# A change to a kernel

A Trainium2 kernel in raw Bass. Each change is traced through the code before it is run; then its result is given, and at the end why.

## The inputs

The reference program's inputs, by name, type and shape:

~~~text
x: float32 [4, 256, 256]
ctx_2048: float32 [4, 64, 256]
mask_BxS2_ik0: int32 [4, 64]
mask_Bx1xSxS2_ff0: float32 [4, 1, 256, 64]
mask_BxS2_bf1: bool [4, 64]
L0_xattn_q_w: float32 [256, 256]
L0_xattn_q_b: float32 [256]
L0_xattn_kv_w: float32 [256, 512]
L0_xattn_kv_b: float32 [512]
L0_xattn_out_w: float32 [256, 256]
L0_xattn_out_b: float32 [256]
L0_xattn_postnorm_w: float32 [256]
L0_xattn_mlp_w1: float32 [256, 1024]
L0_xattn_mlp_b1: float32 [1024]
L0_xattn_mlp_w2: float32 [1024, 256]
L0_xattn_mlp_b2: float32 [256]
L1_xattn_Wq: float32 [256, 256]
L1_xattn_bq: float32 [256]
L1_xattn_Wk: float32 [256, 64]
L1_xattn_bk: float32 [64]
L1_xattn_Wv: float32 [256, 64]
L1_xattn_bv: float32 [64]
L1_xattn_Wo: float32 [256, 256]
L1_xattn_bo: float32 [256]
L1_xattn_gamma: float32 [256]
L1_xattn_beta: float32 [256]
L2_xattn_ln1_scale: float32 [256]
L2_xattn_ln1_offset: float32 [256]
L2_xattn_wq1: float32 [256, 2048]
L2_xattn_bq1: float32 [2048]
L2_xattn_wk1: float32 [256, 2048]
L2_xattn_bk1: float32 [2048]
L2_xattn_wv1: float32 [256, 2048]
L2_xattn_bv1: float32 [2048]
L2_xattn_wo1: float32 [2048, 256]
L2_xattn_bo1: float32 [256]
L2_xattn_bias_k1: float32 [1, 1, 16, 128]
L2_xattn_bias_v1: float32 [1, 1, 16, 128]
L2_xattn_ln2_scale: float32 [256]
L2_xattn_ln2_offset: float32 [256]
L2_xattn_wq2: float32 [256, 2048]
L2_xattn_bq2: float32 [2048]
L2_xattn_wk2: float32 [256, 2048]
L2_xattn_bk2: float32 [2048]
L2_xattn_wv2: float32 [256, 2048]
L2_xattn_bv2: float32 [2048]
L2_xattn_wo2: float32 [2048, 256]
L2_xattn_bo2: float32 [256]
L2_xattn_bias_k2: float32 [1, 1, 16, 128]
L2_xattn_bias_v2: float32 [1, 1, 16, 128]
L2_xattn_ln_mlp_scale: float32 [256]
L2_xattn_ln_mlp_offset: float32 [256]
L2_xattn_w_fc1: float32 [256, 1024]
L2_xattn_b_fc1: float32 [1024]
L2_xattn_w_fc2: float32 [1024, 256]
L2_xattn_b_fc2: float32 [256]
L3_xattn_ln1_w: float32 [256]
L3_xattn_ln1_b: float32 [256]
L3_xattn_q_w: float32 [256, 256]
L3_xattn_q_b: float32 [256]
L3_xattn_k_w: float32 [256, 256]
L3_xattn_k_b: float32 [256]
L3_xattn_v_w: float32 [256, 256]
L3_xattn_v_b: float32 [256]
L3_xattn_cproj_w: float32 [256, 256]
L3_xattn_cproj_b: float32 [256]
L3_xattn_ln2_w: float32 [256]
L3_xattn_ln2_b: float32 [256]
L3_xattn_fc_w: float32 [256, 1024]
L3_xattn_fc_b: float32 [1024]
L3_xattn_proj_w: float32 [1024, 256]
L3_xattn_proj_b: float32 [256]
~~~

## The kernel

This version passes the check below. Parts that the changes do not touch are left out, as marked.

~~~python
from contextlib import ExitStack
import concourse.bass as bass
from concourse import mybir
P = 128
B, S, D, T = 4, 256, 256, 64
NQ = B * S // P
NC = D // P
F = 4 * D
NF = F // P
H0 = 16
H2, DH2 = 16, 128
NK2 = B * T + 1
# ... lines 13 to 19 left out
GROUP = 4
DIRECT = 4
# ... lines 22 to 28 stand in the diff
ACT = mybir.ActivationFunctionType
AX = mybir.AxisListType.X
# ... lines 31 to 45 left out
ROWS = ["L0_out_b", "L0_mlp_b2", "L1_bo", "L1_gamma", "L1_beta", "L2_bo1", "L2_bo2", "L2_b_fc2",
        "L3_cproj_b", "L3_proj_b"]
def column_table():
    at, n = {}, 0
# ... lines 50 to 52 left out
        at[name] = (n, k)
# ... lines 54 to 57 left out
        self.filled, self.drained = filled, drained
# ... lines 59 to 61 left out
        self.tiles = {}
    def take(self, key, drains=1, among=(0, 1, 2)):
        s = next(x for x in self.order if x in among)
        before = self.owed[s]
# ... lines 66 to 69 left out
        self.tiles[key] = (s, self.uses[s], self.owed[s])
        return s, before
    def slot(self, key):
        return self.tiles[key][0]
    def full(self, key):
        s, n, _ = self.tiles[key]
        return self.filled[s], n
    def empty(self, key):
        s, _, n = self.tiles[key]
        return self.drained[s], n
def build(nc, t, out):
    ctx = ExitStack()
    with ctx:
        def sb(name, shape, dt=F32):
            return ctx.enter_context(nc.sbuf_tensor(name, shape, dt))
        def sem(name):
            return ctx.enter_context(nc.semaphore(name))
        wide_ps = ctx.enter_context(nc.psum_tensor("wide_ps", [P, 3, 1024], F32))
        narrow_ps = ctx.enter_context(nc.psum_tensor("narrow_ps", [P, 2, 512], F32))
        wide = Ring([sem(f"wide{i}_filled") for i in range(3)], [sem(f"wide{i}_drained") for i in range(3)])
        narrow = Ring([sem(f"narrow{i}_filled") for i in range(2)], [sem(f"narrow{i}_drained") for i in range(2)])
# ... lines 91 to 97 left out
        rows = sb("rows", [P, len(ROWS), D])
        mask1 = sb("mask1", [P, NQ, T])
        mask3 = sb("mask3", [P, B, T])
        xB = sb("xB", [P, NQ, D])
        xn = sb("xn", [P, NQ, D])
        ctxT = sb("ctxT", [P, NC, B * T])
        ctxD = sb("ctxD", [P, NC, B, 2, T])
# ... lines 105 to 118 left out
        wkrep = sb("wkrep", [P, NC, NC, P])
        bvhot = sb("bvhot", [P, H2, 32])
# ... lines 121 to 126 stand in the diff
                return twins.enter_context(nc.sbuf_tensor(name, shape, F32R))
            xq_r = twin("xq_r", [P, 4112])
            actT_r = twin("actT_r", [P, NC, B * S])
            wstream_r = twin("wstream_r", [P, 8192])
# ... lines 131 to 139 stand in the diff
        probs = sb("probs", [P, 2, 1024])
        scoresflat = scoresb[:].rearrange("p a n -> p (a n)")
        heads = [headbuf[:, 0:HEAD], headbuf[:, HEAD:2 * HEAD],
                 scoresflat[:, 1024:1024 + HEAD], scoresflat[:, 1024 + HEAD:1024 + 2 * HEAD]]
        mask0i = probs[32:33, 0, 0:B * T].bitcast(I32)
        mask3i = headbuf[:, 640:640 + B * T // 4].bitcast(U8)
        xparts = [xq_r[:, 0:2048].rearrange("p (c n) -> p c n", c=NC), actT_r]
        with ExitStack() as first:
            def sb0(name, shape, dt=F32R):
                return first.enter_context(nc.sbuf_tensor(name, shape, dt))
# ... lines 150 to 156 left out
            vctx0 = [vpad_mem[:, 1024 + 256 * b:1280 + 256 * b] for b in range(B)]
            keysum = sb0("keysum0", [P, 4, 2, S], F32)
# ... lines 159 to 165 stand in the diff
        ctx_exp = [wsmall[:, i * 512:(i + 1) * 512] for i in range(4)]
        qscratch = nc.dram_tensor("qscratch", (GROUPS0, QK_ROWS, 8, S), F32).ap()
        kscratch = nc.dram_tensor("kscratch", (GROUPS0, QK_ROWS, 8, KEYS0), F32).ap()
        w0 = wstream
# ... lines 170 to 191 stand in the diff
        out_w1 = wsmall[:, 768:1280].rearrange("p (c n) -> p c n", c=NC)
        vpad1 = region[:, 0:2048].rearrange("p (b r n) -> p b r n", b=B, r=16)
# ... lines 194 to 199 left out
        def kv_weights(a, h):
            g, o = 4 * a + h // GROUP, h % GROUP * P
            at = [w[:, g % 2 * 4096 + 1024:g % 2 * 4096 + 3072].rearrange("p (m c n) -> p m c n", m=2, c=NC)[:, :, :, o:o + P]
                  for w in (wstream, wstream_r)]
            high = probs_r[:, h % 2, 0:512].rearrange("p (m c n) -> p m c n", m=2, c=NC)
            return at[0], high, at[1]
        w3 = [wsmall[:, i * 512:(i + 1) * 512].rearrange("p (c n) -> p c n", c=NC) for i in range(4)]
# ... lines 207 to 213 stand in the diff
        link_pool = sem("pool_step")
# ... lines 215 to 225 left out
        xn_ready = sem("xn_ready")
        x2_ready = sem("x2_ready")
        x_split = sem("mlp_input_split")
        w_high = sem("mlp_weights_high")
        w_split = sem("mlp_weights_split")
        hidden_split = sem("hidden_split")
# ... lines 232 to 239 left out
        prob_ready = sem("probs_normalized")
# ... lines 241 to 247 left out
        def column(name, i=0):
            r = colrow[name][0] + i
            return col[:, r // P, r % P:r % P + 1]
# ... lines 251 to 256 left out
        base = {}
        probcount = [0]
        shiftcount = [0]
        at = 0
# ... lines 261 to 332 left out
        def done3(step):
            return step - 3 if 0 <= step - 3 < NQ else None
        qoff = lambda q: slice(q * P, (q + 1) * P)
# ... lines 336 to 343 left out
        def _(pe):
            mm = nc.tensor.matmul
            def take_wide(key, drains=1, among=(0, 1, 2)):
                s, before = wide.take(key, drains, among)
                if before:
                    pe.wait_ge(wide.drained[s], before)
                return wide_ps[:, s, :], wide.filled[s]
            def take_narrow(key, drains=1, among=(0, 1)):
                s, before = narrow.take(key, drains, among)
                if before:
                    pe.wait_ge(narrow.drained[s], before)
                return narrow_ps[:, s, :], narrow.filled[s]
            def turn(key, src, ready=None, drains=1, halves=(0, 1), among=(0, 1, 2)):
                for half in halves:
                    ps, filled = take_wide((key, half), drains, among)
                    for j in range(4):
# ... lines 360 to 362 left out
                        for c in range(NC):
                            m = nc.tensor.transpose(ps[:, c * 512 + j * P:c * 512 + (j + 1) * P],
                                                    src[:, q, c * P:(c + 1) * P], ident[:])
# ... lines 366 to 439 stand in the diff
                m.then_inc(filled, 1)
# ... lines 441 to 447 left out
            def keys_small(layer, wk):
                ps, filled = take_wide(("k", layer), 2)
                for c in range(NC):
                    for kc in range(NC):
                        m = mm(ps[:, c * 256:(c + 1) * 256], wk(kc, c), ctxT[:, kc, :], start=kc == 0, stop=kc == NC - 1)
                m.then_inc(filled, 1)
# ... lines 454 to 525 left out
                tiles = [take_quarter(("S", step, i)) for i in range(2)]
# ... lines 527 to 603 left out
            for s in range(2):
                pe.wait_ge(quarter.drained[s], quarter.owed[s])
            pe.wait_ge(load["cols"], 16)
            def small_keys1():
                pe.wait_ge(wk_ready, 2)
                keys_small(1, lambda kc, c: wkrep[:, kc, c, :])
# ... lines 610 to 619 stand in the diff
                ps, filled = take_wide(("S", base["1"] + i), among=SCORES)
# ... lines 621 to 720 left out
            def attend2(a):
# ... lines 722 to 724 left out
                for step in range(-3, NQ + 1):
# ... lines 726 to 736 left out
                    if step >= 1:
# ... lines 738 to 748 left out
                        mm(ps[:, 0:D], probsbT[:, u % 2, :], vwb[:, :], start=False, stop=True).then_inc(filled, 1)
# ... lines 750 to 754 left out
            attend2(1)
# ... lines 756 to 774 stand in the diff
                pe.wait_ge(*wide.empty(("T", u)))
                if q == 0:
                    pe.wait_ge(*wide.empty(("v", 3)))
                for c in range(NC):
                    for j in range(4):
# ... lines 780 to 797 stand in the diff
                return dst, src.rearrange("(c p) n -> p c n", p=P)
# ... lines 799 to 802 left out
            sp.dma_start(*halves(q_w0, t["L0_xattn_q_w"])).then_inc(load["q_w0"], 16)
# ... lines 804 to 854 left out
            for g in range(8):
# ... lines 856 to 869 left out
                if g == 3:
                    sp.wait_ge(*narrow.full(("proj", 1, NQ - 1)))
                    for w, key in zip(w3, ("q_w", "k_w", "v_w", "cproj_w")):
                        sp.dma_start(*halves(w, t["L3_xattn_" + key])).then_inc(load["w3"], 16)
# ... lines 874 to 882 stand in the diff
            sp.wait_ge(stored, 16 * NQ)
        @block.scalar
        def _(act):
            act.dma_start(mask0i, t["mask_BxS2_ik0"].rearrange("(a b) k -> a (b k)", a=1)).then_inc(load["mask0"], 16)
            act.dma_start(ctxT[:], t["ctxT"].rearrange("(c p) n -> p c n", p=P)).then_inc(load["ctxT"], 16)
            act.dma_start(col[:].rearrange("p a n -> p (a n)"), t["cols"]).then_inc(load["cols"], 16)
            def evac(dst, src, ring, key, **kw):
                nc.scalar.activation(dst, src, ACT.Identity, **kw).then_inc(ring.drained[ring.slot(key)], 1)
            def turned(key, dst):
# ... lines 892 to 895 left out
            def norm_turned(k, w, b, halves=(0, 1)):
                for half in halves:
                    key = (("ln", k), half)
                    act.wait_ge(*wide.full(key))
                    for c in range(NC):
                        kw = {"scale": column(w, c)}
                        if b:
# ... lines 903 to 935 stand in the diff
                act.wait_ge(*wide.full(key))
                evac(probsT[:, u % 2, :], wide_ps[:, wide.slot(key), :], wide, key)
# ... lines 938 to 994 left out
            def keys_small(layer, kb):
                key = ("k", layer)
                act.wait_ge(*wide.full(key))
                for c in range(NC):
                    evac(kT2[:, c, :], wide_ps[:, wide.slot(key), c * 256:(c + 1) * 256], wide, key, bias=column(kb, c))
# ... lines 1000 to 1008 left out
            for step in range(STEPS0):
                exp0(step)
                for job in side0(step):
                    side0_copy(job)
# ... lines 1013 to 1021 stand in the diff
                    attended(1, *units1[step - 2], "L1_bv")
# ... lines 1023 to 1034 left out
            def weights_high(a, h):
# ... lines 1036 to 1038 left out
                loaded, high, _ = kv_weights(a, h)
# ... lines 1040 to 1061 left out
            def attend2(a):
                u0 = base["2a" if a == 0 else "2b"]
                for step in range(-2, NQ):
# ... lines 1065 to 1068 left out
                    if a == 1 and 2 <= step < 6:
                        if step == 2:
                            act.wait_ge(load["mlp2"], 32)
                            act.wait_ge(*wide.full(("VW", 1, 7)))
                        mlp_high(nc.scalar.copy, 1, step - 2).then_inc(w_high, 1)
            precompute2(0)
            attend2(0)
            precompute2(1)
# ... lines 1077 to 1102 stand in the diff
            chain = [0]
            def link(ins):
                chain[0] += 1
                ins.then_inc(link_dve, 1)
                dve.wait_ge(link_dve, chain[0])
            def stat(k, q):
                src, eps = NORMS[k]
# ... lines 1110 to 1115 left out
            def norm(k, q):
                src, _ = NORMS[k]
# ... lines 1118 to 1124 left out
            NORMS = [(xB, 1e-6), (xA, 1e-6), (xB, 1e-5), (xB, 1e-5), (xB, 1e-5), (xB, 1e-5), (xB, 1e-5)]
# ... lines 1126 to 1133 left out
            def add_residual(key, dst, q, n):
                dve.wait_ge(*narrow.full(key))
                dve.wait_ge(row_added, n * NQ + q + 1)
                v.tensor_tensor(dst[:, q, :], narrow_ps[:, narrow.slot(key), 0:D], dst[:, q, :], ALU.add
                                ).then_inc(narrow.drained[narrow.slot(key)], 1)
            def weights_low(n, chunk):
                dve.wait_ge(w_high, 4 * n + chunk + 1)
                mlp_low(v, n, chunk).then_inc(w_split, 1)
            def x_parts(n, half, ready):
                for key in ready:
                    dve.wait_ge(*key)
                cols = slice(half * 512, (half + 1) * 512)
                v.tensor_copy(xparts[0][:, :, cols], actT[:, :, cols]).then_inc(x_split, 1)
# ... lines 1147 to 1168 stand in the diff
                key = ("S", u)
                dve.wait_ge(*wide.full(key))
                if u >= 2:
                    dve.wait_ge(prob_ready, probcount[u - 2])
# ... lines 1173 to 1184 left out
            def middle(u, n_scores):
                dve.wait_ge(exp_done, shiftcount[u + 1])
                s3 = scoresb[:, u % 3, 0:16 * n_scores].rearrange("p (h k) -> p h k", h=16)
                first = DIRECT if n_scores == T else 0
                link(v.tensor_reduce(sums[:, u % 3, first:], s3[:, first:], AX, ALU.add))
                v.reciprocal(rcp[:, u % 3, :], sums[:, u % 3, :]).then_inc(rcp_ready, 1)
# ... lines 1191 to 1266 left out
            for step in (STEPS0 - 2, STEPS0 - 1):
                for i in range(2):
                    dve.wait_ge(*quarter.empty(("S", step, i)))
                dve.wait_ge(*narrow.full(("ao", 0, *group0(GROUPS0 - 2))))
# ... lines 1271 to 1273 left out
            def last_projections0(fp):
                if fp < 2:
# ... lines 1276 to 1282 stand in the diff
                dve.wait_ge(kv_high, a * H2 + h + 1)
                loaded, high, low = kv_weights(a, h)
                for m in range(2):
                    ins = v.tensor_tensor(low[:, m], loaded[:, m], high[:, m].bitcast(F32), ALU.subtract)
# ... lines 1287 to 1383 left out
            for b in range(B):
                for i in range(2):
                    dst = diagonal(region, 12288 + b * 256 + 16 * i, [(P, NC), (32, 4), (1, 16)])
# ... lines 1387 to 1406 stand in the diff
            chain = [0]
            def link(ins):
                chain[0] += 1
                ins.then_inc(link_pool, 1)
                pool.wait_ge(link_pool, chain[0])
# ... lines 1412 to 1417 left out
            def add_row(q, dst, src, name):
                g.tensor_tensor(dst[:, q, :], src[:, q, :], row(name), ALU.add).then_inc(row_added, 1)
            def rstd_of(k, q):
                pool.wait_ge(stat_ready, k * NQ + q + 1)
                g.tensor_tensor(rstd[:, q:q + 1], veps[:, q:q + 1], mhalf[:], ALU.pow).then_inc(rstd_ready, 1)
            def stream_norm(k, q, before, name):
                if q is not None:
                    rstd_of(k, q)
                if before is not None and name:
                    pool.wait_ge(xn_ready, k * NQ + before + 1)
                    add_row(before, xB, xB, name)
            def shift(u, n_scores):
                pool.wait_ge(max_ready, u + 1)
                s3 = scoresb[:, u % 3, 0:16 * n_scores].rearrange("p (h k) -> p h k", h=16)
                first = DIRECT if n_scores == T else 0
                g.tensor_tensor(s3[:, first:], s3[:, first:],
                                mx[:, u % 3, first:].unsqueeze(2).broadcast_to([P, 16 - first, n_scores]), ALU.subtract
                                ).then_inc(shifted, 1)
# ... lines 1436 to 1506 left out
            def attend(first, n, n_scores, k, done, name):
                for step in range(-2, n + 4):
                    if 0 <= step < n:
                        normalize(first + step, n_scores)
                    if step + 2 < n:
                        shift(first + step + 2, n_scores)
                    stream_norm(k, done(step), done(step - 1), name)
            attend(base["1"], len(units1), T, 1, done1, None)
            for q in range(NQ):
                pool.wait_ge(xn_ready, NQ + q + 1)
                link(g.tensor_tensor(xn[:, q, :], xn[:, q, :], row("L1_gamma"), ALU.mult))
                g.tensor_tensor(xB[:, q, :], xn[:, q, :], row("L1_beta"), ALU.add).then_inc(x2_ready, 1)
# ... lines 1519 to 1521 left out
            attend(base["2b"], NQ, 65, 4, done2, "L2_b_fc2")
# ... lines 1523 to 1536 stand in the diff
    values["xT"], values["ctxT"] = tokens.T, context.T
# ... lines 1538 to 1548 left out
    cols = np.zeros((P, 3 * P), np.float32)
    for name, (at, k) in column_table().items():
# ... lines 1551 to 1565 left out
~~~

## The check

Each version is built for the chip and then run in the instruction-level simulator with its race detector on. The run must end, and the outputs must be finite and agree with the reference within bounds. A version can fail by a data race, a semaphore race, a deadlock, NaN or inf, wrong values, a read of memory that it has not written, or a refusal by the build. The simulator fills memory that was never written with NaN and refuses most reads of bytes that still belong to an earlier tile. The race detector takes semaphore waits and drains, with what follows from them, as order. Queue order serves between TensorE's matmuls and transposes, except in the row-tile case below; on another engine it does not order a compute instruction's write after an earlier compute instruction's read, whatever the distance. It also counts as data races, when nothing orders them, two engines on one PSUM bank and 32-partition quadrant, reads included; two matmuls from different row tiles of one tiling mode into one bank and quadrant; and two Pool instructions in which different Q7 cores both read or both write the same 16 partitions, the cores being counted from each operand's start partition. A wait on an engine's compute instruction covers its earlier compute instructions. Most reads of SBUF or PSUM bytes last written under another tensor's name are refused, padding included.

## Change 1, to the kernel above

~~~diff
--- before.py
+++ after.py
@@ -22,7 +22,8 @@
 TURN_AT = ((10, 14), (4, 6))
 NEG0 = -(2.0 ** 100)
 NEG3 = -3.4028234663852886e38
-TURN_UP = (2, 1, 1)
+TURN_UP = (2, 1)
+W1X = 13312
 SCORES, TURNS = (0, 1), (2,)
 ATTENDED, SIDE = (0,), (1,)
 ALU = mybir.AluOpType
@@ -121,6 +122,7 @@
         vwb = sb("vwb", [P, D])
         HEAD = 528
         headbuf = sb("headbuf", [P, 2 * HEAD])
+        gelu = sb("gelu", [P, 3, 1024])
         kT2 = headbuf[:, 0:NC * B * T].rearrange("p (c n) -> p c n", c=NC)
         with ExitStack() as twins:
             def twin(name, shape):
@@ -131,9 +133,12 @@
             scoresb_r = twin("scoresb_r", [P, 3, 16 * 65])
             probs_r = twin("probs_r", [P, 2, 1024])
             hidden = twin("hidden", [P, 2, NF, 512])
+            twin("behind_hidden", [P, W1X - 2 * NF * 512])
+            w1x_r = twin("w1x_r", [P, 4096])
         xq = sb("xq", [P, 4112])
         xA = xq[:, 2064:4112].rearrange("p (q d) -> p q d", q=NQ)
         qT = xq[:, 0:2048].rearrange("p (c n) -> p c n", c=NC)
+        qT3 = xq[:, 2064:4112].rearrange("p (c n) -> p c n", c=NC)
         actT = sb("actT", [P, NC, B * S])
         wstream = sb("wstream", [P, 8192])
         scoresb = sb("scoresb", [P, 3, 16 * 65])
@@ -159,7 +164,7 @@
             denominv = sb0("denominv0", [P, S], F32)
             ones0 = sb0("ones0", [P, 3, 32], F32)
             vbias0 = sb0("vbias0", [P, D], F32)
-        region = sb("region", [P, 16416])
+        region = sb("region", [P, W1X + 4096])
         maskrow0 = maxrow[32:33, 0, :].bitcast(F32)
         pair_exp = ([scoresb[:, i, 0:1024] for i in range(3)] + [probs[:, i, :] for i in range(2)]
                     + [probsT[:, i, :] for i in range(2)])
@@ -170,22 +175,22 @@
         q_w0 = w0[:, 0:512].rearrange("p (c n) -> p c n", c=NC)
         kv_w0 = w0[:, 512:1536].rearrange("p (c two n) -> p c two n", c=NC, two=2)
         out_w0 = w0[:, 1536:2048].rearrange("p (c n) -> p c n", c=NC)
-        MLP_LOW = [(2048, 4096), (0, 2048), (0, 2048)]
-        MLP_HIGH = [(6144, 0), (4096, 6144), (4096, 6144)]
+        MLP_AT = [[(2048, 6144), (4096, 0)], [(0, 4096), (2048, 6144)], [(0, 2048), (0, 4096)]]
+        def mlp_area(n, which):
+            low, high = MLP_AT[n][which]
+            if (n, which) == (2, 0):
+                return region[:, W1X + low:W1X + low + 2048], w1x_r[:, high:high + 2048], w1x_r[:, low:low + 2048]
+            return wstream[:, low:low + 2048], wstream_r[:, high:high + 2048], wstream_r[:, low:low + 2048]
         def mlp_load(n, which):
-            return wstream[:, MLP_LOW[n][which]:MLP_LOW[n][which] + 2048].rearrange("p (c n) -> p c n", c=(NC, NF)[which])
+            return mlp_area(n, which)[0].rearrange("p (c n) -> p c n", c=(NC, NF)[which])
         def mlp_parts(n, which):
-            return [wstream_r[:, at[n][which]:at[n][which] + 2048].rearrange("p (c n) -> p c n", c=(NC, NF)[which])
-                    for at in (MLP_HIGH, MLP_LOW)]
+            return [part.rearrange("p (c n) -> p c n", c=(NC, NF)[which]) for part in mlp_area(n, which)[1:]]
         def mlp_high(copy, n, chunk):
-            which, o = chunk // 2, chunk % 2 * 1024
-            high, low = MLP_HIGH[n][which] + o, MLP_LOW[n][which] + o
-            return copy(wstream_r[:, high:high + 1024], wstream[:, low:low + 1024])
+            raw, high, _ = (part[:, chunk % 2 * 1024:chunk % 2 * 1024 + 1024] for part in mlp_area(n, chunk // 2))
+            return copy(high, raw)
         def mlp_low(engine, n, chunk):
-            which, o = chunk // 2, chunk % 2 * 1024
-            high, low = MLP_HIGH[n][which] + o, MLP_LOW[n][which] + o
-            return engine.tensor_tensor(wstream_r[:, low:low + 1024], wstream[:, low:low + 1024],
-                                        wstream_r[:, high:high + 1024].bitcast(F32), ALU.subtract)
+            raw, high, low = (part[:, chunk % 2 * 1024:chunk % 2 * 1024 + 1024] for part in mlp_area(n, chunk // 2))
+            return engine.tensor_tensor(low, raw, high.bitcast(F32), ALU.subtract)
         q_w1 = wsmall[:, 0:512].rearrange("p (c n) -> p c n", c=NC)
         k_w1 = wsmall[:, 512:640].rearrange("p (c n) -> p c n", c=NC)
         v_w1 = wsmall[:, 640:768].rearrange("p (c n) -> p c n", c=NC)
@@ -207,7 +212,7 @@
         kbd3 = region[:, 8192:12288].rearrange("p (c b h k) -> p c b h k", c=NC, b=B, h=8)
         vpad3 = region[:, 12288:13312].rearrange("p (b r n) -> p b r n", b=B, r=8)
         load = {k: sem("loaded_" + k) for k in
-                ("x", "xT0", "xT1", "ctxT", "ctxD", "cols", "rows", "xTrest", "mask0", "masks", "v_b0", "q_w0", "k_w0", "v_w0", "out_w0", "mlp0", "w1", "w3", "mlp2", "mlp3")}
+                ("x", "xT0", "xT1", "ctxT", "ctxD", "cols", "rows", "xTrest", "mask0", "masks", "v_b0", "q_w0", "k_w0", "v_w0", "out_w0", "mlp0", "w1", "w3", "mlp2", "mlp3_up", "mlp3_down")}
         ring_loaded = [sem("ring0_loaded"), sem("ring1_loaded")]
         consts = sem("consts_ready")
         link_dve = sem("dve_step")
@@ -366,74 +371,82 @@
                     m.then_inc(filled, 1)
             def norm_turn(k, halves=(0, 1), among=(0, 1, 2)):
                 turn(("ln", k), xn, lambda q: pe.wait_ge(xn_ready, k * NQ + q + 1), 2, halves, among)
-            def queries(layer, w, src_key):
+            def queries1(w, src_key):
                 for c in range(NC):
-                    ps, filled = take_wide(("q", layer, c))
+                    ps, filled = take_wide(("q", 1, c))
                     for half in range(2):
                         pe.wait_ge(*wide.empty((src_key, half)))
                         for kc in range(NC):
                             m = mm(ps[:, half * 512:(half + 1) * 512], w[:, kc, c * P:(c + 1) * P],
                                    actT[:, kc, half * 512:(half + 1) * 512], start=kc == 0, stop=kc == NC - 1)
                     m.then_inc(filled, 1)
+            def queries3(half):
+                ps, filled = take_wide(("q", 3, half), 2)
+                pe.wait_ge(*wide.empty((("ln", 5), half)))
+                for c in range(NC):
+                    for kc in range(NC):
+                        m = mm(ps[:, c * 512:(c + 1) * 512], w3[0][:, kc, c * P:(c + 1) * P],
+                               actT[:, kc, half * 512:(half + 1) * 512], start=kc == 0, stop=kc == NC - 1)
+                m.then_inc(filled, 1)
             PARTS = ((0, 0), (1, 0), (0, 1))
-            def mlp(n, k, between=None, late=None):
-                w1, w2 = mlp_parts(n, 0), mlp_parts(n, 1)
-                def up(half, fp):
-                    ps, filled = take_wide(("up", n, half, fp), 2)
-                    pe.wait_ge(x_split, 2 * (2 * n + half) + 1)
-                    if half == 0 and fp == 0:
-                        pe.wait_ge(w_split, 4 * n + 2)
-                    for j in range(2):
-                        f = 2 * fp + j
-                        for kc in range(NC):
-                            for i, (pw, px) in enumerate(PARTS):
-                                if fp == 0 and j == 0 and kc == 0 and px == 1:
-                                    pe.wait_ge(x_split, 2 * (2 * n + half) + 2)
-                                m = mm(ps[:, j * 512:(j + 1) * 512], w1[pw][:, kc, f * P:(f + 1) * P],
-                                       xparts[px][:, kc, half * 512:(half + 1) * 512],
-                                       start=kc == 0 and i == 0, stop=kc == NC - 1 and i == 2)
-                    m.then_inc(filled, 1)
-                def down(q):
-                    tiles = []
-                    if q == 0:
-                        pe.wait_ge(w_split, 4 * n + 4)
-                    for fs in (range(NF - 2), range(NF - 2, NF)):
-                        for i in range(2):
-                            if 0 in fs:
-                                tiles.append(take_narrow(("down", n, q + i)))
-                            ps, filled = tiles[i]
-                            for f in fs:
-                                if q % 4 == 0 and f % 2 == 0 and i == 0:
-                                    pe.wait_ge(hidden_split, 8 * n + 4 * (q // 4) + f // 2 + 1)
-                                for part, (pw, ph) in enumerate(PARTS):
-                                    m = mm(ps[:, 0:D], hidden[:, ph, f, qoff((q + i) % 4)], w2[pw][:, f, :],
-                                           start=f == 0 and part == 0, stop=f == NF - 1 and part == 2)
-                            if NF - 1 in fs:
-                                m.then_inc(filled, 1)
+            def up(n, half, fp):
+                w1 = mlp_parts(n, 0)
+                ps, filled = take_wide(("up", n, half, fp), 2)
+                pe.wait_ge(x_split, 2 * (2 * n + half) + 1)
+                if half == 0 and fp == 0:
+                    pe.wait_ge(w_split, 4 * n + 2)
+                for j in range(2):
+                    f = 2 * fp + j
+                    for kc in range(NC):
+                        for i, (pw, px) in enumerate(PARTS):
+                            if fp == 0 and j == 0 and kc == 0 and px == 1:
+                                pe.wait_ge(x_split, 2 * (2 * n + half) + 2)
+                            m = mm(ps[:, j * 512:(j + 1) * 512], w1[pw][:, kc, f * P:(f + 1) * P],
+                                   xparts[px][:, kc, half * 512:(half + 1) * 512],
+                                   start=kc == 0 and i == 0, stop=kc == NC - 1 and i == 2)
+                m.then_inc(filled, 1)
+            def down(n, q):
+                w2 = mlp_parts(n, 1)
+                tiles = []
+                if q == 0:
+                    pe.wait_ge(w_split, 4 * n + 4)
+                for fs in (range(NF - 2), range(NF - 2, NF)):
+                    for i in range(2):
+                        if 0 in fs:
+                            tiles.append(take_narrow(("down", n, q + i)))
+                        ps, filled = tiles[i]
+                        for f in fs:
+                            if q % 4 == 0 and f % 2 == 0 and i == 0:
+                                pe.wait_ge(hidden_split, 8 * n + 4 * (q // 4) + f // 2 + 1)
+                            for part, (pw, ph) in enumerate(PARTS):
+                                m = mm(ps[:, 0:D], hidden[:, ph, f, qoff((q + i) % 4)], w2[pw][:, f, :],
+                                       start=f == 0 and part == 0, stop=f == NF - 1 and part == 2)
+                        if NF - 1 in fs:
+                            m.then_inc(filled, 1)
+            def mlp0(between, late):
                 for fp in range(NF // 2):
-                    up(0, fp)
-                    if fp == 0 and late:
+                    up(0, 0, fp)
+                    if fp == 0:
                         late()
-                    if fp == TURN_UP[n]:
-                        norm_turn(k, (1,))
-                up(1, 0)
+                    if fp == TURN_UP[0]:
+                        norm_turn(0, (1,))
+                up(0, 1, 0)
                 for q in range(0, NQ // 2, 2):
-                    down(q)
-                if between:
-                    between()
+                    down(0, q)
+                between()
                 for fp in range(1, NF // 2):
-                    up(1, fp)
+                    up(0, 1, fp)
                 for q in range(NQ // 2, NQ, 2):
-                    down(q)
-            def project(layer, q, w, aokeys):
+                    down(0, q)
+            def project(layer, q, w, aokeys, qT=qT):
                 ps, filled = take_narrow(("proj", layer, q))
                 for key in aokeys:
                     pe.wait_ge(*narrow.empty(key))
                 for c in range(NC):
                     m = mm(ps[:, 0:D], qT[:, c, qoff(q)], w[:, c, :], start=c == 0, stop=c == NC - 1)
                 m.then_inc(filled, 1)
-            def turn_probs(u):
-                ps, filled = take_wide(("T", u), among=TURNS)
+            def turn_probs(u, among=TURNS):
+                ps, filled = take_wide(("T", u), among=among)
                 pe.wait_ge(prob_ready, probcount[u + 1])
                 for j in range(8):
                     m = nc.tensor.transpose(ps[:, j * P:(j + 1) * P], probs[:, u % 2, j * P:(j + 1) * P], ident[:])
@@ -610,10 +623,10 @@
             def last_projections0():
                 side_product0(("proj", NQ - 2), SIDE)
                 side_product0(("proj", NQ - 1), SIDE)
-            mlp(0, 0, small_keys1, last_projections0)
+            mlp0(small_keys1, last_projections0)
             turn("x1T", xA, lambda q: pe.wait_ge(*narrow.empty(("down", 0, q))))
             pe.wait_ge(load["w1"], 16 * 4)
-            queries(1, q_w1, "x1T")
+            queries1(q_w1, "x1T")
             values_small(1, v_w1, 64)
             def scores1(i):
                 q, c = units1[i]
@@ -756,19 +769,18 @@
             pe.wait_ge(load["w3"], 64)
             keys_small(3, lambda kc, c: w3[1][:, kc, c * P:(c + 1) * P])
             values_small(3, w3[2], 256)
-            mlp(1, 4)
-            norm_turn(5)
-            queries(3, w3[0], ("ln", 5))
             def scores3(q):
-                ps, filled = take_wide(("S", base["3"] + q), among=SCORES)
+                ps, filled = take_wide(("S", base["3"] + q))
                 if q == 0:
-                    pe.wait_ge(*wide.empty(("q", 3, 0)))
-                    pe.wait_ge(*wide.empty(("q", 3, 1)))
                     pe.wait_ge(kbd_ready, 4)
+                if q % 4 == 0:
+                    pe.wait_ge(*wide.empty(("q", 3, q // 4)))
                 for c in range(NC):
-                    m = mm(ps[:, c * 512:(c + 1) * 512], qT[:, c, qoff(q)], kbd3[:, c, q // 2, :, :],
+                    m = mm(ps[:, c * 512:(c + 1) * 512], qT3[:, c, qoff(q)], kbd3[:, c, q // 2, :, :],
                            start=True, stop=True)
                 m.then_inc(filled, 1)
+            def turn_probs3(q):
+                turn_probs(base["3"] + q, (0, 1, 2))
             def values3(q):
                 u = base["3"] + q
                 ps, filled = take_narrow(("ao", 3, q), 2)
@@ -780,18 +792,69 @@
                         m = mm(ps[32 * j:32 * j + 32, c * P:(c + 1) * P], vpad3[:, q // 2, 4 * c + j, :],
                                probsT[:, u % 2, (4 * c + j) * P:(4 * c + j + 1) * P], start=True, stop=True)
                 m.then_inc(filled, 1)
-            for step in range(-3, NQ + 2):
-                if step + 3 < NQ:
-                    scores3(step + 3)
-                if 0 <= step < NQ:
-                    turn_probs(base["3"] + step)
-                if 0 <= step - 1 < NQ:
-                    values3(step - 1)
-                if step >= 2:
-                    project(4, step - 2, w3[3], [("ao", 3, step - 2)])
-                if step == NQ:
-                    norm_turn(6, (0,), SCORES)
-            mlp(2, 6)
+            def project3(q):
+                project(4, q, w3[3], [("ao", 3, q)], qT3)
+            up(1, 0, 0)
+            up(1, 0, 1)
+            norm_turn(4, (1,))
+            up(1, 0, 2)
+            up(1, 0, 3)
+            up(1, 1, 0)
+            down(1, 0)
+            down(1, 2)
+            up(1, 1, 1)
+            up(1, 1, 2)
+            norm_turn(5, (0,))
+            up(1, 1, 3)
+            queries3(0)
+            scores3(0)
+            scores3(1)
+            down(1, 4)
+            scores3(2)
+            turn_probs3(0)
+            scores3(3)
+            turn_probs3(1)
+            values3(0)
+            down(1, 6)
+            project3(0)
+            turn_probs3(2)
+            values3(1)
+            project3(1)
+            turn_probs3(3)
+            values3(2)
+            norm_turn(5, (1,))
+            project3(2)
+            values3(3)
+            queries3(1)
+            project3(3)
+            scores3(4)
+            scores3(5)
+            norm_turn(6, (0,))
+            scores3(6)
+            up(2, 0, 0)
+            turn_probs3(4)
+            up(2, 0, 1)
+            turn_probs3(5)
+            values3(4)
+            up(2, 0, 2)
+            project3(4)
+            values3(5)
+            scores3(7)
+            up(2, 0, 3)
+            turn_probs3(6)
+            project3(5)
+            values3(6)
+            down(2, 0)
+            turn_probs3(7)
+            project3(6)
+            values3(7)
+            project3(7)
+            down(2, 2)
+            norm_turn(6, (1,))
+            for fp in range(NF // 2):
+                up(2, 1, fp)
+            down(2, 4)
+            down(2, 6)
         @block.sync
         def _(sp):
             def halves(dst, src):
@@ -874,9 +937,10 @@
             sp.wait_ge(*wide.full(("VW", 1, 5)))
             sp.dma_start(*halves(mlp_load(1, 0), t["L2_xattn_w_fc1"])).then_inc(load["mlp2"], 16)
             sp.dma_start(*halves(mlp_load(1, 1), t["L2_xattn_w_fc2"])).then_inc(load["mlp2"], 16)
-            sp.wait_ge(*narrow.full(("down", 1, NQ - 1)))
-            sp.dma_start(*halves(mlp_load(2, 0), t["L3_xattn_fc_w"])).then_inc(load["mlp3"], 16)
-            sp.dma_start(*halves(mlp_load(2, 1), t["L3_xattn_proj_w"])).then_inc(load["mlp3"], 16)
+            sp.wait_ge(*narrow.full(("proj", 3, NQ - 1)))
+            sp.dma_start(*halves(mlp_load(2, 0), t["L3_xattn_fc_w"])).then_inc(load["mlp3_up"], 16)
+            sp.wait_ge(*wide.full(("up", 1, 1, 3)))
+            sp.dma_start(*halves(mlp_load(2, 1), t["L3_xattn_proj_w"])).then_inc(load["mlp3_down"], 16)
             for q in range(NQ):
                 sp.wait_ge(*narrow.empty(("down", 2, q)))
                 sp.dma_start(out.rearrange("b (h p) d -> p (b h) d", p=P)[:, q, :], xB[:, q, :]).then_inc(stored, 16)
@@ -903,33 +967,37 @@
                             kw["bias"] = column(b, c)
                         evac(actT[:, c, half * 512:(half + 1) * 512],
                              wide_ps[:, wide.slot(key), c * 512:(c + 1) * 512], wide, key, **kw)
-            def queries(layer, b):
+            def queries1(b):
                 for c in range(NC):
-                    key = ("q", layer, c)
+                    key = ("q", 1, c)
                     act.wait_ge(*wide.full(key))
                     evac(qT[:, c, :], wide_ps[:, wide.slot(key), :], wide, key, bias=column(b, c))
-            def mlp(n, func, b1, turned, between=None):
-                if n == 0:
-                    act.wait_ge(*narrow.full(("ao", 0, B - 1, NC - 1)))
-                else:
-                    act.wait_ge(prob_ready, probcount[base["3"] if n == 1 else len(probcount) - 1])
+            def queries3(half):
+                key = ("q", 3, half)
+                act.wait_ge(*wide.full(key))
+                for c in range(NC):
+                    evac(qT3[:, c, half * 512:(half + 1) * 512], wide_ps[:, wide.slot(key), c * 512:(c + 1) * 512],
+                         wide, key, bias=column("L3_q_b", c))
+            def up(n, half, fp, func, b1):
+                key = ("up", n, half, fp)
+                i = 8 * n + 4 * half + fp
+                act.wait_ge(*wide.full(key))
+                if i >= 3:
+                    act.wait_ge(hidden_split, i - 2)
+                for j in range(2):
+                    f = 2 * fp + j
+                    nc.scalar.activation(gelu[:, i % 3, j * 512:(j + 1) * 512],
+                                         wide_ps[:, wide.slot(key), j * 512:(j + 1) * 512], func,
+                                         bias=column(b1, f)).then_inc(wide.drained[wide.slot(key)], 1)
+            def mlp0(between):
                 for half in range(2):
                     for fp in range(NF // 2):
-                        key = ("up", n, half, fp)
-                        i = 4 * half + fp
-                        act.wait_ge(*wide.full(key))
-                        if i >= 3:
-                            act.wait_ge(hidden_split, 8 * n + i - 2)
-                        for j in range(2):
-                            f = 2 * fp + j
-                            nc.scalar.activation(scoresb[:, i % 3, j * 512:(j + 1) * 512],
-                                                 wide_ps[:, wide.slot(key), j * 512:(j + 1) * 512], func,
-                                                 bias=column(b1, f)).then_inc(wide.drained[wide.slot(key)], 1)
-                        if n == 0 and i < 2:
-                            mlp_high(nc.scalar.copy, 0, 2 + i).then_inc(w_high, 1)
-                        if i == TURN_UP[n]:
-                            norm_turned(*turned, (1,))
-                        if i == NF // 2 and between:
+                        up(0, half, fp, ACT.Gelu_apprx_tanh, "L0_mlp_b1")
+                        if half == 0 and fp < 2:
+                            mlp_high(nc.scalar.copy, 0, 2 + fp).then_inc(w_high, 1)
+                        if half == 0 and fp == TURN_UP[0]:
+                            norm_turned(0, "L0_postnorm_w", None, (1,))
+                        if half == 1 and fp == 0:
                             between()
             def probs_turned(u):
                 key = ("T", u)
@@ -1013,9 +1081,9 @@
                 if step in (16, 22):
                     act.wait_ge(load["mlp0"], 32)
                     mlp_high(nc.scalar.copy, 0, step // 22).then_inc(w_high, 1)
-            mlp(0, ACT.Gelu_apprx_tanh, "L0_mlp_b1", (0, "L0_postnorm_w", None), lambda: keys_small(1, "L1_bk"))
+            mlp0(lambda: keys_small(1, "L1_bk"))
             turned("x1T", actT)
-            queries(1, "L1_bq")
+            queries1("L1_bq")
             n1 = len(units1)
             for step in range(-2, n1 + 2):
                 if step - 2 >= 0:
@@ -1077,26 +1145,72 @@
             attend2(1)
             norm_turned(4, "L2_ln_mlp_scale", "L2_ln_mlp_offset", (0,))
             keys_small(3, "L3_k_b")
-            mlp(1, ACT.Gelu, "L2_b_fc1", (4, "L2_ln_mlp_scale", "L2_ln_mlp_offset"))
-            norm_turned(5, "L3_ln1_w", "L3_ln1_b")
-            queries(3, "L3_q_b")
-            for step in range(-2, NQ + 2):
-                if step >= 2:
-                    key = ("ao", 3, step - 2)
-                    act.wait_ge(*narrow.full(key))
-                    for c in range(NC):
-                        evac(qT[:, c, qoff(step - 2)], narrow_ps[:, narrow.slot(key), c * P:(c + 1) * P], narrow, key,
-                             bias=column("L3_v_b", c))
-                if 0 <= step < NQ:
-                    probs_turned(base["3"] + step)
-                if step + 2 < NQ:
-                    exp(base["3"] + step + 2, 1024)
-                if 4 <= step < 8:
-                    act.wait_ge(load["mlp3"], 32)
-                    mlp_high(nc.scalar.copy, 2, step - 4).then_inc(w_high, 1)
-                if step == NQ + 1:
-                    norm_turned(6, "L3_ln2_w", "L3_ln2_b", (0,))
-            mlp(2, ACT.Gelu_apprx_tanh, "L3_fc_b", (6, "L3_ln2_w", "L3_ln2_b"))
+            def attended3(q):
+                key = ("ao", 3, q)
+                act.wait_ge(*narrow.full(key))
+                for c in range(NC):
+                    evac(qT3[:, c, qoff(q)], narrow_ps[:, narrow.slot(key), c * P:(c + 1) * P], narrow, key,
+                         bias=column("L3_v_b", c))
+            def turned3(q):
+                probs_turned(base["3"] + q)
+            def exp3(q):
+                exp(base["3"] + q, 1024)
+            def up1(half, fp):
+                up(1, half, fp, ACT.Gelu, "L2_b_fc1")
+            def up2(half, fp):
+                up(2, half, fp, ACT.Gelu_apprx_tanh, "L3_fc_b")
+            def weights_high2(chunk):
+                act.wait_ge(load["mlp3_up" if chunk < 2 else "mlp3_down"], 16)
+                mlp_high(nc.scalar.copy, 2, chunk).then_inc(w_high, 1)
+            up1(0, 0)
+            up1(0, 1)
+            norm_turned(4, "L2_ln_mlp_scale", "L2_ln_mlp_offset", (1,))
+            up1(0, 2)
+            weights_high2(0)
+            up1(0, 3)
+            weights_high2(1)
+            up1(1, 0)
+            up1(1, 1)
+            up1(1, 2)
+            norm_turned(5, "L3_ln1_w", "L3_ln1_b", (0,))
+            up1(1, 3)
+            queries3(0)
+            exp3(0)
+            exp3(1)
+            exp3(2)
+            turned3(0)
+            turned3(1)
+            attended3(0)
+            exp3(3)
+            weights_high2(2)
+            turned3(2)
+            attended3(1)
+            weights_high2(3)
+            turned3(3)
+            attended3(2)
+            norm_turned(5, "L3_ln1_w", "L3_ln1_b", (1,))
+            attended3(3)
+            queries3(1)
+            exp3(4)
+            norm_turned(6, "L3_ln2_w", "L3_ln2_b", (0,))
+            exp3(5)
+            exp3(6)
+            up2(0, 0)
+            turned3(4)
+            up2(0, 1)
+            turned3(5)
+            attended3(4)
+            up2(0, 2)
+            attended3(5)
+            up2(0, 3)
+            exp3(7)
+            turned3(6)
+            attended3(6)
+            turned3(7)
+            attended3(7)
+            norm_turned(6, "L3_ln2_w", "L3_ln2_b", (1,))
+            for fp in range(NF // 2):
+                up2(1, fp)
         @block.vector
         def _(dve):
             v = nc.vector
@@ -1147,22 +1261,24 @@
                 dve.wait_ge(x_split, 2 * (2 * n + half) + 1)
                 v.tensor_tensor(xparts[1][:, :, cols], actT[:, :, cols], xparts[0][:, :, cols].bitcast(F32), ALU.subtract
                                 ).then_inc(x_split, 1)
-            def mlp(n, k, residual, late=None):
+            def hidden_parts(n, half, fp):
+                if half and fp == 0:
+                    dve.wait_ge(*narrow.full(("down", n, NQ // 2 - 1)))
+                dve.wait_ge(*wide.empty(("up", n, half, fp)))
+                src = gelu[:, (8 * n + 4 * half + fp) % 3].rearrange("p (f n) -> p f n", f=2)
+                high, low = (hidden[:, part, 2 * fp:2 * fp + 2, :] for part in range(2))
+                link(v.tensor_copy(high, src))
+                v.tensor_tensor(low, src, high.bitcast(F32), ALU.subtract).then_inc(hidden_split, 1)
+            def mlp0(residual, late):
                 for half in range(2):
-                    if half:
-                        dve.wait_ge(*narrow.full(("down", n, NQ // 2 - 1)))
                     for fp in range(NF // 2):
-                        if late and half == 0 and fp < 3:
+                        if half == 0 and fp < 3:
                             late(fp)
-                        dve.wait_ge(*wide.empty(("up", n, half, fp)))
-                        src = scoresb[:, (4 * half + fp) % 3, 0:1024].rearrange("p (f n) -> p f n", f=2)
-                        high, low = (hidden[:, part, 2 * fp:2 * fp + 2, :] for part in range(2))
-                        link(v.tensor_copy(high, src))
-                        v.tensor_tensor(low, src, high.bitcast(F32), ALU.subtract).then_inc(hidden_split, 1)
-                        if half == 0 and fp < 2 and n != 1:
-                            weights_low(n, 2 + fp)
-                        if half == 0 and fp == TURN_UP[n]:
-                            x_parts(n, 1, [wide.empty((("ln", k), 1))])
+                        hidden_parts(0, half, fp)
+                        if half == 0 and fp < 2:
+                            weights_low(0, 2 + fp)
+                        if half == 0 and fp == TURN_UP[0]:
+                            x_parts(0, 1, [wide.empty((("ln", 0), 1))])
                     for q in range(half * NQ // 2, (half + 1) * NQ // 2):
                         residual(q)
             def front(u, n, scale, addend, n_scores, bias=None):
@@ -1276,7 +1392,7 @@
                     side0_copy(("proj", NQ - 2 + fp))
                 else:
                     norm(0, NQ - 1)
-            mlp(0, 0, lambda q: add_residual(("down", 0, q), xA, q, 1), last_projections0)
+            mlp0(lambda q: add_residual(("down", 0, q), xA, q, 1), last_projections0)
             dve.wait_ge(load["masks"], 32)
             link(v.tensor_scalar(mask3[:].rearrange("p b k -> p (b k)"), mask3i, 0, NEG3, ALU.is_equal, ALU.mult))
             def kv_low(a, h):
@@ -1387,20 +1503,91 @@
                     src = ps[:, b * 256:(b + 1) * 256].rearrange("p (c j two d) -> p c j two d", c=NC, two=2, d=16)[:, :, :, i, :]
                     v.tensor_copy(dst[64 * i:64 * i + 64], src[64 * i:64 * i + 64]
                                   ).then_inc(wide.drained[wide.slot(("v", 3))], 1)
-            mlp(1, 4, lambda q: stream_norm(5, q, q - 1 if q else None, ("down", 1, q), xB, 5))
-            norm(5, NQ - 1)
-            for step in range(-2, NQ + 4):
-                if 0 <= step < NQ:
-                    middle(base["3"] + step, T)
-                if step + 2 < NQ:
-                    q = step + 2
-                    front(base["3"] + q, 1024, 0.25, mask3[:, q // 2, :].unsqueeze(1).broadcast_to([P, 16, T]), T)
-                if 5 <= step < 7:
-                    weights_low(2, step - 5)
-                q = done3(step)
-                stream_norm(6, q, done3(step - 1), ("proj", 4, q), xB, 6)
+            def front3(q):
+                front(base["3"] + q, 1024, 0.25, mask3[:, q // 2, :].unsqueeze(1).broadcast_to([P, 16, T]), T)
+            def middle3(q):
+                middle(base["3"] + q, T)
+            def down1(q):
+                add_residual(("down", 1, q), xB, q, 5)
+                dve.wait_ge(*narrow.empty(("down", 1, q)))
+                stat(5, q)
+            def proj3(q):
+                add_residual(("proj", 4, q), xB, q, 6)
+                dve.wait_ge(*narrow.empty(("proj", 4, q)))
+                stat(6, q)
+            def down2(q):
+                add_residual(("down", 2, q), xB, q, 7)
+            hidden_parts(1, 0, 0)
+            hidden_parts(1, 0, 1)
+            x_parts(1, 1, [wide.empty((("ln", 4), 1))])
+            hidden_parts(1, 0, 2)
+            hidden_parts(1, 0, 3)
+            down1(0)
+            down1(1)
+            norm(5, 0)
+            down1(2)
+            norm(5, 1)
+            down1(3)
+            norm(5, 2)
+            norm(5, 3)
+            hidden_parts(1, 1, 0)
+            hidden_parts(1, 1, 1)
+            hidden_parts(1, 1, 2)
+            hidden_parts(1, 1, 3)
+            front3(0)
+            front3(1)
+            middle3(0)
+            front3(2)
+            middle3(1)
+            down1(4)
+            down1(5)
+            middle3(2)
+            front3(3)
+            norm(5, 4)
+            norm(5, 5)
+            down1(6)
+            down1(7)
+            middle3(3)
+            norm(5, 6)
+            norm(5, 7)
+            proj3(0)
+            proj3(1)
+            norm(6, 0)
+            proj3(2)
+            norm(6, 1)
+            proj3(3)
+            norm(6, 2)
+            norm(6, 3)
+            front3(4)
+            front3(5)
             x_parts(2, 0, [wide.empty((("ln", 6), 0))])
-            mlp(2, 6, lambda q: add_residual(("down", 2, q), xB, q, 7))
+            middle3(4)
+            front3(6)
+            middle3(5)
+            hidden_parts(2, 0, 0)
+            hidden_parts(2, 0, 1)
+            middle3(6)
+            front3(7)
+            proj3(4)
+            hidden_parts(2, 0, 2)
+            proj3(5)
+            norm(6, 4)
+            hidden_parts(2, 0, 3)
+            norm(6, 5)
+            middle3(7)
+            down2(0)
+            down2(1)
+            proj3(6)
+            proj3(7)
+            norm(6, 6)
+            norm(6, 7)
+            down2(2)
+            down2(3)
+            x_parts(2, 1, [wide.empty((("ln", 6), 1))])
+            for fp in range(NF // 2):
+                hidden_parts(2, 1, fp)
+            for q in range(NQ // 2, NQ):
+                down2(q)
         @block.gpsimd
         def _(pool):
             g = nc.gpsimd
@@ -1523,14 +1710,74 @@
             pool.wait_ge(*narrow.full(("proj", 3, NQ - 1)))
             g.memset(region[:, 12288:13312], 0.0).then_inc(vzero, 1)
             spread_keys(3, kbd3, head16, 8)
-            for q in range(NQ + 1):
-                stream_norm(5, q if q < NQ else None, q - 1 if q else None, "L3_cproj_b")
-            attend(base["3"], NQ, T, 6, done3, "L3_proj_b")
+            def row5(q):
+                pool.wait_ge(xn_ready, 5 * NQ + q + 1)
+                add_row(q, xB, xB, "L3_cproj_b")
+            def row6(q):
+                pool.wait_ge(xn_ready, 6 * NQ + q + 1)
+                add_row(q, xB, xB, "L3_proj_b")
+            def shift3(q):
+                shift(base["3"] + q, T)
+            def normalize3(q):
+                normalize(base["3"] + q, T)
+            def weights_low2(chunk):
+                pool.wait_ge(w_high, 4 * 2 + chunk + 1)
+                pool.wait_ge(w_split, 4 * 2 + chunk)
+                mlp_low(g, 2, chunk).then_inc(w_split, 1)
+            weights_low2(0)
+            weights_low2(1)
+            for q in range(NQ // 2):
+                rstd_of(5, q)
+                if q:
+                    row5(q - 1)
+            row5(3)
+            shift3(0)
+            shift3(1)
+            normalize3(0)
+            shift3(2)
+            normalize3(1)
+            rstd_of(5, 4)
+            rstd_of(5, 5)
+            normalize3(2)
+            shift3(3)
+            row5(4)
+            row5(5)
+            weights_low2(2)
+            rstd_of(5, 6)
+            rstd_of(5, 7)
+            normalize3(3)
+            row5(6)
+            row5(7)
+            rstd_of(6, 0)
+            rstd_of(6, 1)
+            row6(0)
+            rstd_of(6, 2)
+            row6(1)
+            rstd_of(6, 3)
+            row6(2)
+            row6(3)
+            shift3(4)
+            shift3(5)
+            normalize3(4)
+            weights_low2(3)
+            shift3(6)
+            normalize3(5)
+            normalize3(6)
+            shift3(7)
+            rstd_of(6, 4)
+            rstd_of(6, 5)
+            row6(4)
+            row6(5)
+            normalize3(7)
+            rstd_of(6, 6)
+            rstd_of(6, 7)
+            row6(6)
+            row6(7)
 def kernel(**inputs):
     import numpy as np
     import concourse.bacc as bacc
     from concourse.bass_utils import run_bass_kernel_spmd
-    nc = bacc.Bacc("TRN2", target_bir_lowering=False, num_devices=1)
+    nc = bacc.Bacc("TRN2", target_bir_lowering=False, num_devices=1, dynamic_dma_scratch_size=256)
     arrays, args = {}, {}
     values = {name: np.ascontiguousarray(value) for name, value in inputs.items()}
     tokens, context = values["x"].reshape(B * S, D), values["ctx_2048"].reshape(B * T, D)
~~~

### Trace

1. Hunks in order.
- Constants: `TURN_UP` shrinks to two entries; `W1X = 13312`.
- `gelu` [P,3,1024] F32 is added; twins `behind_hidden` (5120 words) and `w1x_r` (4096) follow `hidden`; `qT3` is a view of `xq[:, 2064:4112]`; `region` becomes 17408 words.
- `MLP_AT`/`mlp_area` replace the two tables; layer 3's first weights move to `region`/`w1x_r`.
- `mlp3` becomes `mlp3_up` and `mlp3_down`.
- PE: `queries1`, `queries3(half)`, `up`, `down`, `mlp0`, and a hand-written order for layers 2 and 3. SP: two separately guarded loads.
- ACT, DVE and Pool get matching hand orders; Pool takes over `weights_low2`.
- `dynamic_dma_scratch_size=256`.

2. Twin addresses. Twins: 4112, 2048, 8192, 3120, 2048, then `hidden` 2·8·512 = 8192. Raw: `xq` 4112, `actT` 2048, `wstream` 8192, `scoresb` 3120, `probs` 2048, and `region` after the `first` stack closes. `hidden` therefore lies on region 0:8192 and `w1x_r` on 8192+5120 = 13312 = `W1X`, ending at 17408, the new size. `kbd3` (8192:12288) and `vpad3` (12288:13312) touch neither.

3. Space. `gelu` adds 12288 bytes and `region` 992·4 = 3968, together 16256. The Trainium skill's SBUF page gives a 16 KiB descriptor scratch; cutting it to 256 bytes returns 16128 if 16384 was the setting. The net is 128 bytes more; the earlier total is in left-out lines, so the sum cannot be formed. The cut itself appears sized to the need.

4. Weight areas. Layers 0 and 2 keep their old offsets: (2048,6144),(4096,0) and (0,4096),(2048,6144). Layer 3 up: raw `region` 13312:15360, low part `w1x_r[:, 0:2048]` on the same bytes, high `w1x_r[:, 2048:4096]`. Layer 3 down: raw and low `wstream` 0:2048, high 4096:6144. Does the down load hit live layer-2 weights? `w1` of layer 2 occupies 0:2048 and 4096:6144; SP waits `wide.full(("up", 1, 1, 3))`, its last reader. `w2` of layer 2 is at 2048:4096 and 6144:8192, disjoint.

5. `mlp3_up` waits `("proj", 3, NQ - 1)`, the same guard Pool uses for its memset of `region[:, 12288:13312]`; PE's layer-2 reads precede it. ACT reads raw as `region`, writes high as `w1x_r`; Pool reads those names and writes low as `w1x_r`; PE reads `w1x_r`. Every read has its writer's name.

6. `w_split` now has DVE and Pool as incrementers. Can a Pool increment satisfy `up(1,0,0)`'s wait for 6 or `down(1,0)`'s for 8? Pool first waits `w_split, 4 * 2 + chunk`, so at least 8; then 9..12 in sequence. `up(2,0,0)` needs 10 and `down(2,0)` needs 12. `w_high` stays on ACT. `tensor_tensor` on Pool has SBUF operands only.

7. Removed ACT waits: `("ao", 0, B - 1, NC - 1)` and two on `prob_ready` protected `scoresb` as gelu buffer. `gelu` is private now. Slot i%3 is rewritten after `hidden_split, i - 2`; i=11 needs 9, which `hidden_parts(1,0,0)` gives. For layer 0's `hidden` over the first buffers, DVE waits `wide.empty(("up",...))`, which follows PE's fill and so earlier PE reads. In layer 3, `hidden_parts(2,0,0)` comes after `down1(7)` waited for the last `down` of layer 2. Closed.

8. Counted semaphores need sequential q. DVE `stat(5)` runs 0..3, 4..7, then `stat(6)` 0..7; `norm` follows the same order. Pool `row5` 0..7 precede `row6` 0..7, so `row_added` 49 means row5(0) and 57 means row6(0). `x_parts` runs (1,0) elsewhere, then (1,1),(2,0),(2,1), giving 9 and 10 for `(2,0)`. `front3`, `exp3`, `shift3`, `middle3` and `normalize3` each go 0..7.

9. `probsT[:, u % 2]` has no explicit WAR wait in `probs_turned`. PE must put `turn_probs3(u)` after `values3(u-2)`: T2 follows v0, T3 v1, T4 v2, T5 v3, T6 v4, T7 v5. The T fill carries the order. `qT3`: `attended3(q)` overwrites q after `scores3(q)` and `values3(q)` on PE; `queries3(1)` touches columns 512 and up only. `xq_r[:, 0:2048]` no longer shares with queries, so `up(2,...)` may overlap attention.

10. `actT`: `norm_turned(5,(0,))` follows all of `up(1,0,*)` on PE; `(5,(1,))` follows `up(1,1,3)`; `(6,(0,))` follows `queries3(0)`; `(6,(1,))` follows `queries3(1)`. `xn`: `norm(6,0)` follows `proj3(0)`, filled after `norm_turn(5,(0,))`; `norm(6,4)` follows `proj3(4)`, after `norm_turn(5,(1,))`.

11. Could the hand orders deadlock? Taking the wide ring as oldest slot first, each take waits for the third before it. Start: `up102` needs `up100` drained; ACT does it at once. Middle: T0 needs S0 drained by `front3(0)` and normalize0, from `middle3(0)`, from `exp3(0)`, from `shift3(0)`; none needs T0. `front3(2)` needs S2, issued before T0. `exp3(2)` needs `shift3(2)`, after normalize0.

12. Narrow ring: d17 needs ao0 drained by `attended3(0)`, after `turned3(1)`; T1 precedes `down(1,6)`. Then p1 needs `proj3(0)`, which follows `norm(5,7)`; Pool reaches `rstd_of(5,7)` after `weights_low2(2)`, whose `weights_high2(2)` precedes `turned3(2)`. No cycle.

13. Late part: `exp3(7)` needs `front3(7)` and `shift3(7)`, the latter after normalize6, after `middle3(6)`, which follows `hidden_parts(2,0,1)`; ACT has issued `up2(0,1)`. S7 needs `up(2,0,1)` drained: done. p6 needs d20 drained by `down2(0)`, whose row6(0) is early; ao7 needs d21, drained by `down2(1)`, before `proj3(6)`. `down(2,2)` needs ao7 and p7 drained, given by `attended3(7)` and `proj3(7)`, both ahead of `down2(2)`. The orders finish.

14. Drain counts: `queries3` takes 2 with two evacuations, `up` 2 with two activations, T and S one as before. No two engines use a bank unordered.

15. Weighing: no fault found. The riskiest new access is the low part written over raw weights in `region` on Pool, closed by `pool.wait_ge(w_high, 4 * 2 + chunk + 1)`. Remaining doubt is the unsummed space and left-out waits in `normalize` and `norm`. The forecast is that it passes.

Verdict before the run: it passes the check (chance of passing: 77 in 100).

### Result

The version passed the check. It also gave the right result on a Trainium2 chip.

## Why change 1 passed

A near version read memory that it had not written, or went out of bounds:

~~~text
RuntimeError: Attempt to read data for sbuf tensor gelu (id: 48) accessed memory that's potentially conflicting with
  - hidden (line 128, 
~~~

From that version to this one:

~~~diff
--- before.py
+++ after.py
@@ -123,4 +123,5 @@
         HEAD = 528
         headbuf = sb("headbuf", [P, 2 * HEAD])
+        gelu = sb("gelu", [P, 3, 1024])
         kT2 = headbuf[:, 0:NC * B * T].rearrange("p (c n) -> p c n", c=NC)
         with ExitStack() as twins:
@@ -143,5 +144,4 @@
         scoresb = sb("scoresb", [P, 3, 16 * 65])
         probs = sb("probs", [P, 2, 1024])
-        gelu = sb("gelu", [P, 3, 1024])
         scoresflat = scoresb[:].rearrange("p a n -> p (a n)")
         heads = [headbuf[:, 0:HEAD], headbuf[:, HEAD:2 * HEAD],
~~~

The version holds because `gelu = sb("gelu", [P, 3, 1024])` stands after `headbuf` and before `with ExitStack() as twins:`. The twins' space is reused by the tensors allocated after that block closes, and `gelu` lies outside it.

The near version had that line after `probs`. Ahead of it stood `xq` 4112, `actT` 2048, `wstream` 8192, `scoresb` 3120 and `probs` 2048 words, 19520 in all. The twins put the same 19520 words ahead of `hidden`, so `gelu` lay on the first 3072 words of `hidden`.

In `hidden_parts(0, 0, 0)`, `src` is words 0:1024 of `gelu` and `high` is words 0:1024 of `hidden`: the same bytes. After `link(v.tensor_copy(high, src))`, the subtraction reads `src` although those bytes were last written as `hidden`. The message names `gelu` and `hidden`; that this is the refused read is likely.

The rule, from the check, refuses most reads of bytes last written under another tensor's name. The near placement would also have moved `region` by 3072 words, off `w1x_r` at `W1X`; this is not run separately.

The trace in hindsight. The forecast was right. Step 2 decided most: 19520 words lie ahead of both `hidden` and `region`, and 13312 + 4096 = 17408 matches the twins' end.

Step 7 says "`gelu` is private now". That is true, but it gives no allocation order, which is the point where the near version broke. Step 15 names the Pool low part as riskiest instead.

Step 3 rested on a guess, "if 16384 was the setting". Steps 14 and 15 leaned on left-out lines: the drain of S inside `front`, and `normalize` and `norm`. The pass settles the space, those waits under the simulator, and the hand orders in steps 11 to 13.

To carry over. When a new buffer joins a layout whose tensors reuse a closed stack's addresses, add up the words ahead of it in both stacks: its place in the allocation order decides whether it overlays a live tensor and whether later twins still line up.
